# A change to a kernel

A Trainium2 kernel in raw Bass. Each change is traced through the code before it is run; then its result is given, and at the end why.

## The inputs

The reference program's inputs, by name, type and shape:

~~~text
x: float32 [8, 512, 256]
ctx_768: float32 [8, 1024, 192]
L0_xattn_w_q: float32 [256, 1024]
L0_xattn_w_kv: float32 [192, 2048]
L0_xattn_w_out: float32 [1024, 256]
L0_xattn_b_out: float32 [256]
L0_ffn_Wr: float32 [256, 8]
L0_ffn_br: float32 [8]
L0_ffn_W1: float32 [8, 256, 256]
L0_ffn_b1: float32 [8, 256]
L0_ffn_W2: float32 [8, 256, 256]
L0_ffn_b2: float32 [8, 256]
L1_xattn_q_w: float32 [256, 256]
L1_xattn_q_b: float32 [256]
L1_xattn_k_w: float32 [256, 192]
L1_xattn_k_b: float32 [256]
L1_xattn_v_w: float32 [256, 192]
L1_xattn_v_b: float32 [256]
L1_xattn_o_w: float32 [256, 256]
L1_xattn_o_b: float32 [256]
L1_ffn_W_in: float32 [256, 1024]
L1_ffn_b_in: float32 [1024]
L1_ffn_W_out: float32 [1024, 256]
L1_ffn_b_out: float32 [256]
~~~

## The kernel

This version passes the check below. Parts that the changes do not touch are left out, as marked.

~~~python
from contextlib import ExitStack
import concourse.bass as bass
from concourse import mybir
F32 = mybir.dt.float32
F32R = mybir.dt.float32r
I32 = mybir.dt.int32
U32 = mybir.dt.uint32
ALU = mybir.AluOpType
ACT = mybir.ActivationFunctionType
AX = mybir.AxisListType
P = 128
B, NQ, D = 8, 512, 256
NK, DC = 1024, 192
DC1 = DC - P
QT = NQ // P
KT = NK // P
DCH = D // P
EPS = 1e-5
H0, HD0 = 16, 64
NP = H0 // 2
SCALE0 = HD0 ** -0.5
MS = 4 * QT
# ... lines 23 to 26 left out
NG, GH = 4, 4
QD = 32
JQ = D // HD1
# ... lines 30 to 40 left out
        self.set = parity
        self.loads = b * (NP // 2) + half + 1
def pair(b, p):
    return Pair(b, p, p // 2, p % 2)
def pair_in_loop(b, h, u):
    return Pair(b, 2 * h + 1 + u, h + (u + 1) // 2, (1 + u) % 2)
def row_statistics(nc, dve, xb, stats, mv, veps, s_ln, before):
    for qt in range(QT):
        nc.vector.bn_stats(stats[:, qt, :], xb[qt]).then_inc(s_ln, 1)
    dve.wait_ge(s_ln, before + 4)
    nc.vector.memset(veps, 0.0).then_inc(s_ln, 1)
    for qt in range(QT):
        nc.vector.bn_aggr(mv[:, qt, :], stats[:, qt, :]).then_inc(s_ln, 1)
    dve.wait_ge(s_ln, before + 9)
    nc.vector.tensor_scalar(veps, mv[:, :, 1], EPS, None, ALU.add).then_inc(s_ln, 1)
def scale_rows(nc, dve, xb, mv, rstd, xn, s_rstd, count, s_done):
    dve.wait_ge(s_rstd, count)
    for qt in range(QT):
        nc.vector.tensor_scalar(xn[:, qt, :], xb[qt], mv[:, qt, 0:1], rstd[:, qt:qt + 1],
                                ALU.subtract, ALU.mult).then_inc(s_done, 1)
def normalise_rows(nc, dve, xb, stats, mv, veps, rstd, xn, s_ln, s_rstd, b, count):
    row_statistics(nc, dve, xb, stats, mv, veps[:], s_ln, 14 * b)
    scale_rows(nc, dve, xb, mv, rstd, xn, s_rstd, count, s_ln)
def first_attention(nc, ident, ones, mhalf, d, wk_parts, ctx_parts, x_next):
    with ExitStack() as ctx:
        def sb(name, shape, dt=F32):
            return ctx.enter_context(nc.sbuf_tensor("a0_" + name, shape, dt))
        def psum(name, shape):
# ... lines 69 to 77 stand in the diff
        wv = sb("wv", [P, 4, H0 * HD0], F32R)
        wq = sb("wq", [P, 2, DCH, P])
        wk = sb("wk", [P, 2, 4, P], F32R)
        wout = sb("wout", [P, NP, D])
        bout = sb("bout", [P, D])
        stats = sb("stats", [P, QT, 6])
        mv = sb("mv", [P, QT, 2])
        veps = sb("veps", [P, QT])
        rstd = sb("rstd", [P, QT])
        xn = sb("xn", [P, QT, D])
        xnT = sb("xnT", [P, DCH, NQ])
        v_all = sb("v_all", [P, KT, H0 * HD0])
        v_pair = sb("v_pair", [P, 2, KT, P])
        k_hh = sb("k_hh", [P, 2, 2, NK], F32R)
        k_lm = sb("k_lm", [P, 2, 2, NK], F32R)
# ... lines 93 to 102 stand in the diff
        ps_m = psum("m", [P, 2, 512])
        ps_o = psum("o", [P, NQ])
        ps_x = psum("x", [P, NQ])
        out_banks = [ps_o[:], ps_x[:], ps_m[:, 0, :], ps_m[:, 1, :]]
        s_first = sem("ident_and_first_x")
# ... lines 108 to 112 left out
        s_cl = sem("ctx_low")
        s_cs = sem("ctx_parts_stored")
        s_xin = sem("x_in")
        s_xres = sem("x_res")
# ... lines 117 to 119 left out
        s_w = [sem("w_loaded0"), sem("w_loaded1")]
        s_vp = [sem("v_pair0"), sem("v_pair1")]
        s_ln = sem("ln_steps")
        s_rstd = sem("rstd")
        s_bias = sem("bias_added")
        s_tr = sem("transposed")
        s_xnT = sem("xnT_ready")
        s_vps = sem("v_projected")
        s_va = sem("v_kept_by_act")
        s_vd = sem("v_kept_by_dve")
# ... lines 130 to 135 stand in the diff
        s_mrow = sem("max_rows")
        s_mkept = sem("max_rows_kept")
        s_qk = sem("scores")
        s_exp = sem("exp_done")
        s_pv = sem("pv_done")
        s_acc = sem("sums_added")
        s_sel = sem("selectors")
        s_oraw = sem("o_raw_kept")
        s_den = sem("den_done")
        s_rec = sem("recip_done")
        s_ot = sem("oT_ready")
# ... lines 147 to 153 stand in the diff
        def split_tasks():
            for raw, out in ((raw_v, wv), (raw_k, pieces_k)):
                yield raw[:, 0, :], out[:, 0, :], None, out[:, 1, :]
                yield raw[0:DC1, 1, :], out[0:DC1, 2, :], out[DC1:P, 2, :], out[0:DC1, 3, :]
        block = ctx.enter_context(nc.Block())
        @block.sync
# ... lines 160 to 182 stand in the diff
                sp.dma_start(ctx_raw[0:DC1, 1, :],
                             d["ctxT"][bass.ds(b, 1), P:DC, :].rearrange("a k n -> k (a n)")
                             ).then_inc(s_ctx, 16)
            def store(b):
                sp.wait_ge(s_x, QT * (b + 1))
# ... lines 188 to 197 stand in the diff
                                 part[:].bitcast(F32)).then_inc(s_cs, 16)
# ... lines 199 to 215 stand in the diff
            sp.dma_start(raw_k[:, 0, :].rearrange("p (a n) -> p a n", a=NP),
                         d["wk"][:, 0:P, :].rearrange("a k n -> k a n")).then_inc(s_raw, 16)
            sp.dma_start(raw_k[0:DC1, 1, :].rearrange("p (a n) -> p a n", a=NP),
                         d["wk"][:, P:DC, :].rearrange("a k n -> k a n")).then_inc(s_raw, 16)
            sp.dma_start(bout[:], d["bout"]).then_inc(s_const, 16)
# ... lines 221 to 233 stand in the diff
            batch(B - 1, False, True)
            store(B - 1)
            sp.wait_ge(s_xs, 16 * B)
            sp.wait_ge(s_cs, 48 * B)
        @block.tensor
        def _(pe):
            def turn_queries(b):
                pe.wait_ge(s_ln, 14 * (b + 1))
                for c in range(DCH):
                    for qt in range(QT):
                        mm = pe.transpose(ps_m[:, c, qt * P:(qt + 1) * P], xn[:, qt, c * P:(c + 1) * P],
# ... lines 245 to 251 stand in the diff
                    for context, piece, rows in ctx_weights:
                        mm = pe.matmul(ps_m[:, n, :], wk[0:rows, u, piece, :], context[:, keys],
                                       start=(piece == 0 and context is ctx_weights[0][0]), stop=(piece == 3))
                    mm.then_inc(s_kq, 1)
            def project_q(pr, before):
                u = pr.set
                if before is not None:
                    pe.wait_ge(s_rec, before.g + 1)
                pe.matmul(ps_x[:], wq[:, u, 0, :], xnT[:, 0, :], start=True, stop=False)
# ... lines 261 to 279 stand in the diff
                mm.then_inc(s_mrow, 1)
            def scores(pr, t, among=None):
# ... lines 282 to 288 stand in the diff
                    pe.matmul(ps_t[t % 2][:, hd, :], k_hh[:, u, hd, keys], q_hl[:, u, hd, :],
                              start=True, stop=False)
                if among is not None:
                    max_scores(*among)
                for hd in range(2):
                    if t == 0:
                        pe.wait_ge(s_mkept, 2 * pr.g + 1 + hd)
                    mm = pe.matmul(ps_t[t % 2][:, hd, :], k_lm[0:HD0 + 2, u, hd, keys],
                                   q_hm[0:HD0 + 2, u, hd, :], start=False, stop=True)
                mm.then_inc(s_qk, 1)
            def probs_v(pr, t):
                pe.wait_ge(s_exp, KT * pr.g + t + 1)
                for hd in range(2):
                    mm = pe.matmul(ps_o[hd * HD0:(hd + 1) * HD0, :],
                                   v_pair[:, pr.set, t, hd * HD0:(hd + 1) * HD0], prob[:, t % RING, hd, :],
                                   start=(t == 0), stop=(t == KT - 1))
                mm.then_inc(s_pv, 1)
            def denominators(pr):
# ... lines 307 to 322 stand in the diff
                if nx is not None:
                    project_k(nx)
                pe.wait_ge(s_vp[pr.set], 16 * pr.loads)
                pe.wait_ge(s_oraw, pr.g)
                probs_v(pr, 0)
                if nx is not None:
# ... lines 329 to 335 stand in the diff
                    if todo:
                        max_scores(*todo.pop(0))
                    if t + 1 < KT:
                        scores(pr, t + 1, todo.pop(0) if todo else None)
                    if todo:
                        max_scores(*todo.pop(0))
# ... lines 342 to 353 left out
            def project_out(b):
                pe.wait_ge(s_ot, NP * (b + 1))
# ... lines 356 to 361 left out
            def batch(b, last):
# ... lines 363 to 368 left out
                if last:
                    attend(pair(b, NP - 1), pair(b, NP - 2), None)
                    pe.wait_ge(s_rec, NP * b + NP - 1)
# ... lines 372 to 380 left out
            pe.sem_inc(s_pv, KT)
            pe.sem_inc(s_den, 2)
            pe.wait_ge(s_first, 32)
            turn_queries(0)
            pe.wait_ge(s_xnT, 1)
            pe.wait_ge(s_cl, 2)
            pe.wait_ge(s_wl, 2)
            first = pair(0, 0)
# ... lines 389 to 395 left out
            max_rows(first)
            pe.wait_ge(s_const, 32)
            pe.wait_ge(s_sel, 4)
            with pe.Fori(0, B - 1) as b:
# ... lines 400 to 402 left out
        def _(act):
            def exps(pr, t):
                act.wait_ge(s_qk, KT * pr.g + t + 1)
                act.wait_ge(s_pv, KT * (pr.g + 1) + t - RING + 1)
                act.wait_ge(s_acc, (KT - 1) * (pr.g + 1) + (max(t - RING, 1) if t >= RING else t - RING + 1))
# ... lines 408 to 434 stand in the diff
                    out, whole = ctx_high[:], ctx_raw[:, 0, :]
                else:
                    out, whole = ctx_tail[0:DC1, :], ctx_raw[0:DC1, 1, :]
                nc.scalar.copy(out, whole).then_inc(s_ch, 1)
            def attend(pr, nx, turned=None, split=None):
                for t in range(KT):
                    exps(pr, t)
                    if split is not None and t in (2, 7):
                        if t == 2:
                            act.wait_ge(s_kq, 3 * NP * split)
                            act.wait_ge(s_cs, 48 * split)
                        split_context_high(split, t // 7)
                    if nx is None:
                        continue
                    if t == 0 and turned is not None:
# ... lines 450 to 461 stand in the diff
            def keep_v(b, t):
                act.wait_ge(s_vps, KT * b + t + 1)
                nc.scalar.copy(v_all[:, t, :], ps_t[0][:].rearrange("p a n -> p (a n)")).then_inc(s_va, 1)
            def batch(b, last):
                attend(pair(b, 0), pair(b, 1))
                with act.Fori(0, NP // 2 - 2) as h:
                    for u in range(2):
                        attend(pair_in_loop(b, h, u), pair_in_loop(b, h, u + 1))
                attend(pair(b, NP - 3), pair(b, NP - 2))
                attend(pair(b, NP - 2), pair(b, NP - 1), split=None if last else b + 1)
                if last:
                    attend(pair(b, NP - 1), None)
# ... lines 474 to 479 left out
            act.wait_ge(s_first, 32)
            for hd in range(2):
                for u in range(2):
                    nc.scalar.mul(k_lm[HD0:HD0 + 2, u, hd, :],
                                  ident[HD0:HD0 + 2, HD0 + hd:HD0 + hd + 1].to_broadcast([2, NK]), -1.0
# ... lines 485 to 488 left out
            for whole, high, second, _low in split_tasks():
                nc.scalar.copy(high, whole).then_inc(s_wh, 1)
                if second is not None:
                    nc.scalar.copy(second, whole).then_inc(s_wh, 1)
            keep_turned(0)
            keep_v(0, 0)
# ... lines 495 to 507 stand in the diff
            batch(B - 1, True)
# ... lines 509 to 514 stand in the diff
                    low, whole, high = ctx_low[:], ctx_raw[:, 0, :], ctx_high[:]
                else:
# ... lines 517 to 533 stand in the diff
                nc.vector.tensor_reduce(mhalves[:, qt, hd, n:n + 1], ps_m[:, n, :],
                                        AX.X, ALU.max).then_inc(s_max, 1)
# ... lines 536 to 548 stand in the diff
                                        oT[:, bass.ds(pr.p, 1), :].rearrange("p a n -> p (a n)"),
# ... lines 550 to 556 stand in the diff
                    for c in range(MS):
                        if split is not None and c == MS // 2:
                            split_context_low(split, 0)
                        take_max(nx, c)
# ... lines 561 to 567 left out
            def batch(b, last):
                if not last:
                    dve.wait_ge(s_tr, b + 1)
                    dve.wait_ge(s_xin, 16 * (b + 1))
                    normalise_rows(nc, dve, rows, stats, mv, veps, rstd, xn, s_ln, s_rstd,
                                   b + 1, b + 2)
                attend(None, pair(b, 1))
                with dve.Fori(0, NP // 2 - 2) as h:
                    attend(pair_in_loop(b, h, -1), pair_in_loop(b, h, 1))
                    attend(pair_in_loop(b, h, 0), pair_in_loop(b, h, 2))
# ... lines 578 to 588 stand in the diff
                        keep_v(b + 1, t)
                dve.wait_ge(s_bias, b + 1)
                for qt in range(QT):
                    dve.wait_ge(s_out, QT * b + qt + 1)
# ... lines 593 to 599 stand in the diff
                dve.wait_ge(s_wh, n // 2 * 3 + n % 2 + 1)
                nc.vector.tensor_tensor(low, whole, high, ALU.subtract).then_inc(s_wl, 1)
            first = pair(0, 0)
            for t in range(KT):
                if t == KT // 2:
                    split_low(first)
                if t % 2:
                    keep_v(0, t)
                for c in FIRST_MAXIMA.get(t, []):
                    take_max(first, c)
            join_max(first)
            with dve.Fori(0, B - 1) as b:
                batch(b, False)
# ... lines 613 to 618 stand in the diff
            def add_bias(b):
# ... lines 620 to 631 stand in the diff
                                            prob[:, t % RING], ALU.add).then_inc(s_acc, 1)
            def batch(b, last):
                if not last:
# ... lines 635 to 643 stand in the diff
                batch(b, False)
            batch(B - 1, True)
def experts(nc, x_sb, ident, mhalf, d, x_before):
    with ExitStack() as ctx:
        def sb(name, shape, dt=F32):
            return ctx.enter_context(nc.sbuf_tensor("e_" + name, shape, dt))
        def psum(name, shape):
            return ctx.enter_context(nc.psum_tensor("e_" + name, shape, F32))
        def sem(name):
            return ctx.enter_context(nc.semaphore("e_" + name))
# ... lines 654 to 666 left out
        stats = sb("stats", [P, QT, 6])
        mv = sb("mv", [P, QT, 2])
        veps = sb("veps", [P, QT])
        rstd = sb("rstd", [P, QT])
        xn = sb("xn", [P, QT, D])
# ... lines 672 to 689 left out
        s_ln = sem("ln_steps")
        s_rstd = sem("rstd")
        s_tr = sem("transposed")
        s_xnT = sem("xnT_ready")
        s_w = [sem("w_loaded0"), sem("w_loaded1")]
# ... lines 695 to 701 left out
        def _(sp):
            x_view = x_before.rearrange("(t p) f -> p t f", p=P)
            sp.dma_start(x8[:], x_before.rearrange("(b q) f -> b q f", b=B)[:, 0, :]).then_inc(s_x8, 16)
            sp.dma_start(x_sb[:, 0:QT, :], x_view[:, 0:QT, :]).then_inc(s_x0, 16)
# ... lines 706 to 713 left out
            with sp.Fori(0, B // 2) as i:
                for u in range(2):
                    sp.wait_ge(s_x, QT * (2 * i + u))
                    for k in range(2):
# ... lines 718 to 720 left out
                        sp.dma_start(w1[:, u, k], d["w1"][one].rearrange("e (c k) n -> k (e c) n", k=P)
                                     ).then_inc(s_w[u], 16)
                        sp.dma_start(w2[:, u, k], d["w2"][one].rearrange("e (c k) n -> k (e c) n", k=P)
                                     ).then_inc(s_w[u], 16)
                        sp.dma_start(b1[:, u, k], d["b1"][one].rearrange("e p t -> p (e t)")
                                     ).then_inc(s_w[u], 16)
                        sp.dma_start(b2[:, u, k], d["b2"][one].rearrange("e p n -> p (e n)")
                                     ).then_inc(s_w[u], 16)
        @block.tensor
        def _(pe):
# ... lines 731 to 739 left out
            def turn_rows(b):
                pe.wait_ge(s_ln, 14 * (b + 1))
# ... lines 742 to 746 left out
            def two_batches(i, last):
                for u in range(2):
                    b = 2 * i + u
                    pe.wait_ge(s_xnT, b + 1)
                    pe.wait_ge(s_w[u], 128 * (i + 1))
# ... lines 752 to 776 left out
        def _(act):
            def keep_turned(b):
                act.wait_ge(s_tr, b + 1)
                nc.scalar.copy(xnT[:, :, bass.ds(b * NQ, NQ)], ps_tr[:]).then_inc(s_xnT, 1)
            def two_batches(i, last):
                for u in range(2):
                    b = 2 * i + u
                    for n in range(4):
                        act.wait_ge(s_h, 4 * b + n + 1)
                        if n == 0:
                            act.wait_ge(s_y, QT * b)
                            act.wait_ge(s_w[u], 128 * (i + 1))
# ... lines 789 to 797 left out
        def _(dve):
# ... lines 799 to 805 left out
            nc.vector.tensor_scalar(xn8[:], x8[:], mv8[:, 0:1], rs8[:], ALU.subtract, ALU.mult).then_inc(s_rt, 1)
# ... lines 807 to 836 left out
        def _(pool):
            pool.wait_ge(s_rt, 3)
            nc.gpsimd.tensor_tensor(rs8[:], ve8[:], mhalf[0:B, 0:1], ALU.pow).then_inc(s_rp, 1)
            def rstd_of(b):
                pool.wait_ge(s_ln, 14 * b + 10)
                nc.gpsimd.tensor_tensor(rstd[:], veps[:], mhalf[:, 0:QT], ALU.pow).then_inc(s_rstd, 1)
            def two_batches(i, last):
                for u in range(2):
# ... lines 845 to 847 left out
                    pool.wait_ge(s_w[u], 128 * (i + 1))
                    pool.wait_ge(s_ln, 14 * (b + 1))
# ... lines 850 to 856 left out
                    nc.gpsimd.tensor_tensor(xb, xb, bias[:].unsqueeze(1).to_broadcast([P, QT, D]),
                                            ALU.subtract).then_inc(s_bt, 1)
# ... lines 859 to 862 left out
def second_attention(nc, x_sb, ident, mhalf, d, ctx_parts, x_dram, spare, s_win, s_xs):
    with ExitStack() as ctx:
        def sb(name, shape, dt=F32):
            return ctx.enter_context(nc.sbuf_tensor("a1_" + name, shape, dt))
        def psum(name, shape):
            return ctx.enter_context(nc.psum_tensor("a1_" + name, shape, F32))
        def sem(name):
            return ctx.enter_context(nc.semaphore("a1_" + name))
# ... lines 871 to 873 left out
        ctx_tail = sb("ctx_tail", [P, NK], F32R)
        wqp = sb("wqp", [P, DCH, NG, P])
        wvp = sb("wvp", [P, 4, NG, P], F32R)
        wv = sb("wv", [P, 4, D], F32R)
# ... lines 878 to 882 left out
        stats = sb("stats", [P, QT, 6])
        mv = sb("mv", [P, QT, 2])
        veps = sb("veps", [P, QT])
        rstd = sb("rstd", [P, QT])
        xn = spare[:, 0:QT, :]
# ... lines 888 to 897 left out
        recip = sb("recip", [P, JQ])
# ... lines 899 to 903 left out
        ps_m = psum("m", [P, 2, 512])
        ps_o = psum("o", [P, NQ])
        ps_x = psum("x", [P, NQ])
# ... lines 907 to 912 left out
        s_ln = sem("ln_steps")
        s_rstd = sem("rstd")
# ... lines 915 to 919 left out
        s_kq = sem("vq_projected")
        s_hi = sem("vq_split_hi")
        s_lo = sem("vq_split_lo")
# ... lines 923 to 925 left out
        s_mx = sem("max_scores")
# ... lines 927 to 930 left out
        s_qk = sem("scores")
        s_exp = sem("exp_done")
        s_pv = sem("pv_done")
        s_oraw = sem("o_raw_kept")
        s_rec = sem("recip_done")
        s_on = sem("o_normalised")
        s_otr = sem("o_transposed")
        s_ot = sem("oT_ready")
# ... lines 939 to 941 left out
        CMB = 2 * QT * GH
# ... lines 943 to 954 left out
        def _(sp):
            sp.dma_start(raw_p[:, 0], d["v1_wp"][0:P].rearrange("p g n -> p (g n)")).then_inc(s_raw, 16)
            sp.dma_start(raw_p[0:DC1, 1], d["v1_wp"][P:DC].rearrange("p g n -> p (g n)")).then_inc(s_raw, 16)
            sp.dma_start(raw_v[:, 0], d["v1_w"][0:P]).then_inc(s_raw, 16)
            sp.dma_start(raw_v[0:DC1, 1], d["v1_w"][P:DC]).then_inc(s_raw, 16)
# ... lines 960 to 963 left out
            def stack(G, n, u, first=False):
                if first:
                    sp.wait_ge(s_lo, 3 * G + 3)
                else:
                    sp.wait_ge(s_mkept, 2 * G)
                for h in range(GH):
                    rows = slice(QD * h, QD * (h + 1))
                    for dst, src in ((0, vh), (1, vh), (2, vl)):
                        sp.dma_start(vs[QD * dst:QD * (dst + 1), u, h, :].bitcast(F32),
                                     src[rows, u, :].bitcast(F32)).then_inc(s_st[u], 16)
                    for dst, src in ((0, qh), (1, ql), (2, qh)):
                        sp.dma_start(qs[QD * dst:QD * (dst + 1), u, h, :].bitcast(F32),
                                     src[rows, u, :].bitcast(F32)).then_inc(s_st[u], 16)
            def load_context(b):
                for c, part in enumerate((ctx_high, ctx_low, ctx_tail)):
                    sp.dma_start(part[:].bitcast(F32),
                                 ctx_parts[bass.ds(b, 1), :, c, :].rearrange("a p k -> p (a k)")
                                 ).then_inc(s_ctx, 16)
            def batch(b, left):
                G = NG * b
                stack(G + 2, 2, 0)
                if left:
                    sp.wait_ge(s_kq, 3 * (G + 3) + 2)
# ... lines 987 to 991 left out
                else:
                    sp.wait_ge(s_kq, 3 * NG * B)
                    sp.dma_start(spare[:], d["winT"].rearrange("(t p) k -> p t k", p=P)).then_inc(s_win, 16)
                sp.wait_ge(s_x, QT * (b + 1))
                sp.dma_start(x_dram.rearrange("(t p) f -> p t f", p=P)[:, bass.ds(b * QT, QT), :],
                             x_sb[:, bass.ds(b * QT, QT), :]).then_inc(s_xs, 16)
# ... lines 998 to 1005 left out
        def _(pe):
            def turn_queries(b, c):
                pe.wait_ge(s_ln, 14 * (b + 1))
# ... lines 1009 to 1011 left out
            def project(G, n, c, between=None):
                if c > 0:
                    pe.wait_ge(s_lo, 3 * G + c)
                if c < 2:
# ... lines 1016 to 1021 left out
                    mm.then_inc(s_kq, 1)
                else:
# ... lines 1024 to 1026 left out
                    pe.matmul(ps_x[:], wqp[:, 1, n, :], xnT[:, 1, :], start=False, stop=True).then_inc(s_kq, 1)
            def max_scores(G, u, c):
                qt, h, k = c // (2 * GH), c // 2 % GH, c % 2
                if c == 0:
                    pe.wait_ge(s_hi, 3 * G + 3)
                if c >= 2:
                    pe.wait_ge(s_max, CMB * G + c - 1)
                rows = slice(QD * h, QD * (h + 1))
                pe.matmul(ps_m[:, k, :], qh[rows, u, qt * P:(qt + 1) * P], vh[rows, u, k * 512:(k + 1) * 512],
                          start=True, stop=True).then_inc(s_mx, 1)
# ... lines 1037 to 1042 left out
            def scores(G, u, t, j):
                keys = slice(t * P, (t + 1) * P)
                if t > 0:
                    pe.wait_ge(s_exp, 2 * KT * G + 2 * t + j - 1)
                else:
                    pe.wait_ge(s_mkept, 2 * G + 1 + j)
                for h in range(2):
                    mm = pe.matmul(ps_t[j][:, h, :], vs[:, u, 2 * j + h, keys], qs[:, u, 2 * j + h, :],
                                   start=True, stop=True)
                mm.then_inc(s_qk, 1)
            def probs_v(G, n, t):
# ... lines 1054 to 1057 left out
                mm.then_inc(s_pv, 1)
            def attend(b, n, left):
                G, u = NG * b + n, n % 2
                todo = list(range(CMB)) if n < NG - 1 or left else []
# ... lines 1062 to 1067 left out
                for t in range(KT):
# ... lines 1069 to 1076 left out
                    if t == 1:
                        pe.wait_ge(s_oraw, G)
# ... lines 1079 to 1082 left out
                    if ahead and n == 2 and t in (0, 2):
                        if t == 2:
                            pe.wait_ge(s_lo, 3 * (G + 2) + 1)
# ... lines 1086 to 1096 left out
                if n < NG - 1 or left:
                    if ahead:
                        pe.wait_ge(s_lo, 3 * (G + 3))
# ... lines 1100 to 1115 left out
            def batch(b, left):
# ... lines 1117 to 1127 left out
                pe.wait_ge(s_ot, b + 1)
# ... lines 1129 to 1134 left out
            pe.sem_inc(s_pv, KT)
# ... lines 1136 to 1145 left out
            for t in range(KT):
# ... lines 1147 to 1149 left out
                if t in (1, 3, 5):
                    pe.wait_ge(s_lo, 3 + t // 2)
                    project(1, 1, t // 2)
            pe.wait_ge(s_lo, 6)
# ... lines 1154 to 1161 left out
        def _(act):
            def exps(G, t, j):
                act.wait_ge(s_qk, 2 * KT * G + 2 * t + j + 1)
                act.wait_ge(s_pv, KT * (G + 1) + t - RB + 1)
                nc.scalar.activation(prob[:, t % RB, 2 * j:2 * j + 2, :], ps_t[j][:, :, :], ACT.Exp,
                                     scale=SCALE1).then_inc(s_exp, 1)
            def split_high(G, n, c):
                u = n % 2
                act.wait_ge(s_kq, 3 * G + c + 1)
                out = vh[:, u, c * 512:(c + 1) * 512] if c < 2 else qh[:, u, :]
                nc.scalar.activation(out, ps_x[:], ACT.Identity,
                                     bias=(bvp if c < 2 else bqp)[:, n:n + 1]).then_inc(s_hi, 1)
            def keep_turned(b, c):
                act.wait_ge(s_tr, DCH * b + c + 1)
                nc.scalar.copy(xnT[:, c, :].rearrange("p (j r) -> p r j", j=JQ),
                               ps_x[:].rearrange("p (r j) -> p r j", j=JQ)).then_inc(s_xnT, 1)
# ... lines 1178 to 1197 left out
            def batch(b, left):
# ... lines 1199 to 1201 left out
                nc.scalar.copy(oT[:], ps_m[:]).then_inc(s_ot, 1)
            act.wait_ge(s_raw, 64)
            for whole, high, second, _low in split_tasks():
                nc.scalar.copy(high, whole).then_inc(s_wh, 1)
                if second is not None:
                    nc.scalar.copy(second, whole).then_inc(s_wh, 1)
# ... lines 1208 to 1225 left out
        def _(dve):
            def rows_of(b):
                return [x_sb[:, bass.ds(b * QT + qt, 1), :].rearrange("p a f -> p (a f)") for qt in range(QT)]
            def split_low(G, n, c):
                u = n % 2
                dve.wait_ge(s_hi, 3 * G + c + 1)
                half = slice(c * 512, (c + 1) * 512)
                high, low = (vh[:, u, half], vl[:, u, half]) if c < 2 else (qh[:, u, :], ql[:, u, :])
                nc.vector.scalar_tensor_tensor(low, ps_x[:], (bvp if c < 2 else bqp)[:, n:n + 1], high,
                                               ALU.add, ALU.subtract).then_inc(s_lo, 1)
# ... lines 1236 to 1244 left out
            def keep_o(G):
                dve.wait_ge(s_pv, KT * (G + 2))
                dve.wait_ge(s_on, G)
                nc.vector.transpose(o_rows[:].rearrange("p j f -> p (j f)"), ps_o[:]).then_inc(s_oraw, 1)
# ... lines 1249 to 1338 left out
def quantised_layer(nc, ident, ones, mhalf, d, x_dram, out, spare, s_win, s_xs):
    x_view = x_dram.rearrange("(t p) f -> p t f", p=P)
    out_view = out.rearrange("(t p) f -> p t f", p=P)
    with ExitStack() as ctx:
        def sb(name, shape, dt=F32, to=ctx):
            return to.enter_context(nc.sbuf_tensor("f_" + name, shape, dt))
# ... lines 1345 to 1365 left out
        def psum(name, shape, to=ctx):
            return to.enter_context(nc.psum_tensor("f_" + name, shape, F32))
        def sem(name):
            return ctx.enter_context(nc.semaphore("f_" + name))
# ... lines 1370 to 1385 left out
        def whole_amax(block, key, cols, steps, turned):
            part, row, low, every, scale, inv = amax[key]
# ... lines 1388 to 1411 left out
        with ExitStack() as ab:
            win = sb("win", [P, DCH, FF], F32R, to=ab)
            xnT = sb("xnT", [P, DCH, B * NQ], to=ab)
            with ExitStack() as a:
                xt = hid[:, 0:2, :].rearrange("p a (t f) -> p (a t) f", f=D)
                xn = sb("xn", [P, 2, QT, D], to=a)
                stats = sb("stats", [P, 2, QT, 6], to=a)
                mv = sb("mv", [P, 2, QT, 2], to=a)
                veps = sb("veps", [P, 2, QT], to=a)
                rstd = sb("rstd", [P, 2, QT], to=a)
# ... lines 1422 to 1428 left out
                s_ln = sem("ln_steps")
                s_rstd = sem("rstd")
# ... lines 1431 to 1610 left out
        s_w = sem("h_whole")
# ... lines 1612 to 1741 left out
def build(nc, d, out):
    with ExitStack() as ctx:
        def sb(name, shape, to=ctx):
            return to.enter_context(nc.sbuf_tensor(name, shape, F32))
# ... lines 1746 to 1749 left out
        x_dram = nc.dram_tensor("x_between", (B * NQ, D), F32, kind="Internal").ap()
# ... lines 1751 to 1755 left out
        wk_parts = nc.dram_tensor("wk_parts", (NP, P, 4, P), F32, kind="Internal").ap()
# ... lines 1757 to 1767 left out
def layouts(x, ctx_768, L0_xattn_w_q, L0_xattn_w_kv, L0_xattn_w_out, L0_xattn_b_out,
# ... lines 1769 to 1773 left out
    rows = lambda v: c(np.broadcast_to(v, (P, v.shape[-1])))
# ... lines 1775 to 1819 left out
~~~

## The check

Each version is built for the chip and then run in the instruction-level simulator with its race detector on. The run must end, and the outputs must be finite and agree with the reference within bounds. A version can fail by a data race, a semaphore race, a deadlock, NaN or inf, wrong values, a read of memory that it has not written, or a refusal by the build. The simulator fills memory that was never written with NaN and refuses most reads of bytes that still belong to an earlier tile. The race detector takes semaphore waits and drains, with what follows from them, as order. Queue order serves between TensorE's matmuls and transposes, except in the row-tile case below; on another engine it does not order a compute instruction's write after an earlier compute instruction's read, whatever the distance. It also counts as data races, when nothing orders them, two engines on one PSUM bank and 32-partition quadrant, reads included; two matmuls from different row tiles of one tiling mode into one bank and quadrant; and two Pool instructions in which different Q7 cores both read or both write the same 16 partitions, the cores being counted from each operand's start partition. A wait on an engine's compute instruction covers its earlier compute instructions. Most reads of SBUF or PSUM bytes last written under another tensor's name are refused, padding included.

## Change 1, to the kernel above

~~~diff
--- before.py
+++ after.py
@@ -69,9 +69,9 @@
             return ctx.enter_context(nc.psum_tensor("a0_" + name, shape, F32))
         def sem(name):
             return ctx.enter_context(nc.semaphore("a0_" + name))
-        x_in = sb("x_in", [P, QT, D])
         x_res = sb("x_res", [P, QT, D])
         ctx_raw = sb("ctx_raw", [P, 2, NK])
+        x_in = ctx_raw[:, 1, :].rearrange("p (t f) -> p t f", f=D)
         ctx_high = sb("ctx_high", [P, NK], F32R)
         ctx_low = sb("ctx_low", [P, NK], F32R)
         ctx_tail = sb("ctx_tail", [P, NK], F32R)
@@ -93,10 +93,14 @@
         q_hl = sb("q_hl", [P, 2, 2, NQ], F32R)
         q_hm = sb("q_hm", [P, 2, 2, NQ], F32R)
         prob = sb("prob", [P, RING, 2, NQ])
-        prob_sum = sb("prob_sum", [P, 2, 2, NQ])
+        prob_sum = sb("prob_sum", [P, 2, NQ])
         o_raw = sb("o_raw", [P, NQ])
         recip = sb("recip", [P, NQ])
         oT = sb("oT", [P, NP, NQ])
+        kh_n = sb("kh_n", [P, NK], F32R)
+        kl_n = sb("kl_n", [P, NK], F32R)
+        ql_n = sb("ql_n", [P, NQ], F32R)
+        qz = sb("qz", [P, 2, NQ], F32R)
         mhalves = sb("mhalves", [P, QT, 2, 2])
         mcol = sb("mcol", [P, 2, QT, 2])
         ps_t = [psum(f"t{i}", [P, 2, NQ]) for i in range(2)]
@@ -130,6 +134,8 @@
         s_kq = sem("kq_projected")
         s_hi = sem("kq_split_hi")
         s_lo = sem("kq_split_lo")
+        s_stk = sem("kq_stacked")
+        s_zero = sem("zero_fills")
         s_mx = sem("max_scores")
         s_max = sem("max_taken")
         s_mcol = sem("max_of_halves")
@@ -147,7 +153,9 @@
         s_out = sem("out_projected")
         s_x = sem("x_updated")
         ctx_weights = ((ctx_high[:], 0, P), (ctx_low[:], 0, P), (ctx_high[:], 1, P),
-                       (ctx_tail[:], 2, P), (ctx_tail[0:DC1], 3, DC1))
+                       (ctx_tail[:], 2, P), (ctx_tail[:], 3, P))
+        ZEROS = 3
+        STACKS = 16 * 12
         raw_v = oT[:, 0:4, :].rearrange("p (c a) n -> p c (a n)", c=2)
         raw_k = oT[:, 4:8, :].rearrange("p (c a) n -> p c (a n)", c=2)
         pieces_k = k_hh[:].rearrange("p u h k -> p (u h) k")
@@ -160,23 +168,40 @@
         def _(sp):
             x_view = d["x"].rearrange("(t p) f -> p t f", p=P)
             x_out = x_next.rearrange("(t p) f -> p t f", p=P)
-            sp.dma_start(x_in[:], x_view[:, 0:QT, :]).then_inc(s_first, 16)
+            sp.dma_start(x_res[:], x_view[:, 0:QT, :]).then_inc(s_first, 16)
             sp.dma_start(ident[:], d["ident"]).then_inc(s_first, 16)
             def load_w(pr, col):
                 u = pr.set
                 sp.dma_start(wq[:, u], d["wq"][bass.ds(col, 1)].rearrange("a (c k) n -> k (a c) n", k=P)
                              ).then_inc(s_w[u], 16)
-                sp.dma_start(wk[:, u, 0:3, :].bitcast(F32),
-                             wk_parts[bass.ds(col, 1), :, 0:3, :].rearrange("a p c n -> p (a c) n")
+                sp.dma_start(wk[:, u, :, :].bitcast(F32),
+                             wk_parts[bass.ds(col, 1), :, :, :].rearrange("a p c n -> p (a c) n")
                              ).then_inc(s_w[u], 16)
-                sp.dma_start(wk[0:DC1, u, 3, :].bitcast(F32),
-                             wk_parts[bass.ds(col, 1), 0:DC1, 3, :].rearrange("a p n -> p (a n)")
-                             ).then_inc(s_w[u], 16)
-            def load_next(nx):
+            def load_weights(nx):
                 sp.wait_ge(s_kq, 3 * nx.g - 3)
                 load_w(nx, nx.p)
+            def load_values(nx):
                 sp.wait_ge(s_pv, KT * nx.g)
                 sp.dma_start(v_pair[:, nx.set], v_all[:, :, bass.ds(nx.p * P, P)]).then_inc(s_vp[nx.set], 16)
+            def stack(nx):
+                u = nx.set
+                heads = (slice(0, HD0), slice(HD0, P))
+                def move(dst, src):
+                    sp.dma_start(dst.bitcast(F32), src.bitcast(F32)).then_inc(s_stk, 16)
+                sp.wait_ge(s_hi, 3 * nx.g + 1)
+                for hd in range(2):
+                    move(k_hh[heads[0], u, hd, :], kh_n[heads[hd], :])
+                    move(k_hh[heads[1], u, hd, :], kh_n[heads[hd], :])
+                sp.wait_ge(s_hi, 3 * nx.g + 3)
+                for hd in range(2):
+                    move(q_hl[heads[0], u, hd, :], qz[heads[hd], hd, :])
+                    move(q_hm[heads[0], u, hd, :], qz[heads[hd], hd, :])
+                sp.wait_ge(s_lo, 3 * nx.g + 1)
+                for hd in range(2):
+                    move(k_lm[heads[0], u, hd, :], kl_n[heads[hd], :])
+                sp.wait_ge(s_lo, 3 * nx.g + 3)
+                for hd in range(2):
+                    move(q_hl[heads[1], u, hd, :], ql_n[heads[hd], :])
             def load_context(b):
                 sp.dma_start(ctx_raw[:, 0, :], d["ctxT"][bass.ds(b, 1), 0:P, :].rearrange("a k n -> k (a n)")
                              ).then_inc(s_ctx, 16)
@@ -188,10 +213,8 @@
                 sp.dma_start(x_out[:, bass.ds(b * QT, QT), :], x_res[:]).then_inc(s_xs, 16)
             def batch(b, first, last):
                 if not last:
-                    sp.wait_ge(s_ln, 14 * (b + 1))
+                    sp.wait_ge(s_cl, 2 * (b + 1))
                     sp.dma_start(x_in[:], x_view[:, bass.ds((b + 1) * QT, QT), :]).then_inc(s_xin, 16)
-                    sp.wait_ge(s_cl, 2 * (b + 1))
-                    load_context(b + 1)
                 sp.wait_ge(s_cl, 2 * (b + 1))
                 for c, part in enumerate((ctx_high, ctx_low, ctx_tail)):
                     sp.dma_start(ctx_parts[bass.ds(b, 1), :, c, :].rearrange("a p k -> p (a k)"),
@@ -199,17 +222,32 @@
                 sp.wait_ge(s_va, KT // 2 * (b + 1))
                 sp.wait_ge(s_vd, KT // 2 * (b + 1))
                 sp.dma_start(v_pair[:, 0], v_all[:, :, 0:P]).then_inc(s_vp[0], 16)
-                load_next(pair(b, 1))
+                load_weights(pair(b, 1))
+                load_values(pair(b, 1))
                 if not first:
                     store(b - 1)
                     sp.wait_ge(s_xs, 16 * b)
                 sp.dma_start(x_res[:], x_view[:, bass.ds(b * QT, QT), :]).then_inc(s_xres, 16)
-                with sp.Fori(0, NP // 2 - 1) as h:
-                    load_next(pair_in_loop(b, h, 1))
-                    load_next(pair_in_loop(b, h, 2))
                 if not last:
-                    sp.wait_ge(s_kq, 3 * NP * (b + 1))
+                    sp.wait_ge(s_ln, 14 * (b + 2))
+                    load_context(b + 1)
+                load_weights(pair(b, 2))
+                stack(pair(b, 1))
+                load_values(pair(b, 2))
+                with sp.Fori(0, NP // 2 - 2) as h:
+                    for v in range(2):
+                        load_weights(pair_in_loop(b, h, v + 2))
+                        stack(pair_in_loop(b, h, v + 1))
+                        load_values(pair_in_loop(b, h, v + 2))
+                load_weights(pair(b, NP - 1))
+                stack(pair(b, NP - 2))
+                load_values(pair(b, NP - 1))
+                if not last:
+                    sp.wait_ge(s_kq, 3 * (NP * (b + 1) - 1))
                     load_w(pair(b + 1, 0), 0)
+                stack(pair(b, NP - 1))
+                if not last:
+                    stack(pair(b + 1, 0))
             load_context(0)
             sp.dma_start(raw_v[:, 0, :], d["wv"][0:P, :]).then_inc(s_raw, 16)
             sp.dma_start(raw_v[0:DC1, 1, :], d["wv"][P:DC, :]).then_inc(s_raw, 16)
@@ -221,13 +259,14 @@
             sp.dma_start(wout[:], d["wout"].rearrange("(h p) f -> p h f", p=P)).then_inc(s_const, 16)
             sp.wait_ge(s_wh, 6)
             sp.wait_ge(s_wl, 4)
+            sp.wait_ge(s_zero, ZEROS)
             for c in range(4):
-                rows = P if c < 3 else DC1
-                sp.dma_start(wk_parts[:, 0:rows, c, :].rearrange("a p n -> p a n"),
-                             pieces_k[0:rows, c, :].bitcast(F32).rearrange("p (a n) -> p a n", a=NP)
+                sp.dma_start(wk_parts[:, :, c, :].rearrange("a p n -> p a n"),
+                             pieces_k[:, c, :].bitcast(F32).rearrange("p (a n) -> p a n", a=NP)
                              ).then_inc(s_ws, 16)
             sp.wait_ge(s_ws, 64)
             load_w(pair(0, 0), 0)
+            stack(pair(0, 0))
             batch(0, True, False)
             with sp.Fori(1, B - 1) as b:
                 batch(b, False, False)
@@ -245,7 +284,7 @@
                                           ident[:])
                 mm.then_inc(s_tr, 1)
             def project_k(pr):
-                pe.wait_ge(s_w[pr.set], 48 * pr.loads)
+                pe.wait_ge(s_w[pr.set], 32 * pr.loads)
                 u = pr.set
                 for n in range(2):
                     keys = slice(n * 512, (n + 1) * 512)
@@ -261,19 +300,16 @@
                 pe.matmul(ps_x[:], wq[:, u, 1, :], xnT[:, 1, :], start=False, stop=True).then_inc(s_kq, 1)
             def max_scores(pr, c):
                 hd, qt, n = c // (MS // 2), c // 2 % QT, c % 2
-                u = pr.set
                 if c == 0:
-                    pe.wait_ge(s_lo, 4 * pr.g + 2)
-                    pe.wait_ge(s_hi, 8 * pr.g + 4)
+                    pe.wait_ge(s_lo, 3 * pr.g + 1)
+                    pe.wait_ge(s_hi, 3 * pr.g + 3)
                 elif c >= 2:
                     pe.wait_ge(s_max, MS * pr.g + c - 1)
-                if c == MS // 2:
-                    pe.wait_ge(s_hi, 8 * pr.g + 5)
-                pe.matmul(ps_m[:, n, :], q_hl[0:HD0, u, hd, qt * P:(qt + 1) * P],
-                          k_hh[0:HD0, u, hd, n * 512:(n + 1) * 512], start=True, stop=True).then_inc(s_mx, 1)
+                pe.matmul(ps_m[:, n, :], qz[:, hd, qt * P:(qt + 1) * P],
+                          kh_n[:, n * 512:(n + 1) * 512], start=True, stop=True).then_inc(s_mx, 1)
             def max_rows(pr):
                 pe.wait_ge(s_mcol, pr.g + 1)
-                pe.wait_ge(s_lo, 4 * pr.g + 4)
+                pe.wait_ge(s_lo, 3 * pr.g + 3)
                 for qt in range(QT):
                     mm = pe.matmul(ps_x[HD0:HD0 + 2, qt * P:(qt + 1) * P], mcol[:, pr.set, qt, :],
                                    ident[:], start=True, stop=True)
@@ -282,7 +318,7 @@
                 u = pr.set
                 keys = slice(t * P, (t + 1) * P)
                 if t == 0:
-                    pe.wait_ge(s_hi, 8 * pr.g + 8)
+                    pe.wait_ge(s_stk, STACKS * (pr.g + 1))
                 if t >= 2:
                     pe.wait_ge(s_exp, KT * pr.g + t - 1)
                 for hd in range(2):
@@ -307,16 +343,16 @@
                 pe.wait_ge(s_acc, (KT - 1) * (pr.g + 2))
                 for hd in range(2):
                     mm = pe.matmul(ps_x[hd * HD0:(hd + 1) * HD0, :], ones[:, 0:HD0],
-                                   prob_sum[:, pr.set, hd, :], start=True, stop=True)
+                                   prob_sum[:, hd, :], start=True, stop=True)
                 mm.then_inc(s_den, 1)
             def attend(pr, before, nx, turned=None):
-                steps = {2: [0, 1], 3: [2, 3, 4], 4: [5, 6, 7], 5: [8, 9, 10], 6: [11, 12, 13, 14], 7: [15]}
+                steps = {2: [0, 1], 3: [2, 3, 4], 4: [5, 6, 7, 8], 5: [9, 10, 11, 12], 6: [13, 14, 15]}
                 scores(pr, 0)
                 if turned is not None:
                     turn_queries(turned)
+                scores(pr, 1)
                 if before is not None:
                     denominators(before)
-                scores(pr, 1)
                 if turned is not None:
                     pe.wait_ge(s_xnT, turned + 1)
                     pe.wait_ge(s_cl, 2 * (turned + 1))
@@ -329,7 +365,7 @@
                     project_q(nx, before)
                 for t in range(1, KT):
                     todo = [(nx, c) for c in steps.get(t, [])] if nx is not None else []
-                    if len(todo) > 2 or t == KT - 1 and todo:
+                    if len(todo) > 2:
                         max_scores(*todo.pop(0))
                     if t > 1:
                         probs_v(pr, t - 1)
@@ -408,27 +444,20 @@
                 nc.scalar.activation(prob[:, t % RING], ps_t[t % 2][:, :, :], ACT.Exp,
                                      scale=SCALE0).then_inc(s_exp, 1)
             def split_high(nx):
-                u = nx.set
                 act.wait_ge(s_kq, 3 * nx.g + 2)
+                nc.scalar.copy(kh_n[:], ps_m[:].rearrange("p a n -> p (a n)")).then_inc(s_hi, 1)
+                act.wait_ge(s_kq, 3 * nx.g + 3)
                 for hd in range(2):
                     rows = slice(hd * HD0, (hd + 1) * HD0)
-                    nc.scalar.copy(k_hh[rows, u, hd, :], ps_m[rows, :, :].rearrange("p a n -> p (a n)")).then_inc(s_hi, 1)
-                act.wait_ge(s_kq, 3 * nx.g + 3)
-                for hd in range(2):
-                    nc.scalar.copy(q_hl[0:HD0, u, hd, :], ps_x[hd * HD0:(hd + 1) * HD0, :]).then_inc(s_hi, 1)
-            def stack_k_high(nx, hd):
-                u = nx.set
-                act.wait_ge(s_hi, 8 * nx.g + 1 + hd)
-                nc.scalar.copy(k_hh[(1 - hd) * HD0:(2 - hd) * HD0, u, hd, :],
-                               k_hh[hd * HD0:(hd + 1) * HD0, u, hd, :]).then_inc(s_hi, 1)
-            def stack_q_high(nx, hd):
-                u = nx.set
-                act.wait_ge(s_hi, 8 * nx.g + 3 + hd)
-                nc.scalar.copy(q_hm[0:HD0, u, hd, :], q_hl[0:HD0, u, hd, :]).then_inc(s_hi, 1)
+                    nc.scalar.copy(qz[rows, hd, :], ps_x[rows, :]).then_inc(s_hi, 1)
             def keep_max_rows(nx):
                 act.wait_ge(s_mrow, nx.g + 1)
                 for hd in range(2):
                     nc.scalar.copy(q_hm[HD0:HD0 + 2, nx.set, hd, :], ps_x[HD0:HD0 + 2, :]).then_inc(s_mkept, 1)
+            def keep_o(pr):
+                act.wait_ge(s_pv, KT * (pr.g + 2))
+                act.wait_ge(s_ot, pr.g)
+                nc.scalar.copy(o_raw[:], ps_o[:]).then_inc(s_oraw, 1)
             def split_context_high(b, c):
                 act.wait_ge(s_ctx, 32 * (b + 1))
                 if c == 0:
@@ -450,12 +479,9 @@
                         keep_turned(turned)
                     if t == 1:
                         split_high(nx)
-                    if t in (3, 4):
-                        stack_k_high(nx, 4 - t)
-                    if t in (5, 6):
-                        stack_q_high(nx, t - 5)
                 if nx is not None:
                     keep_max_rows(nx)
+                keep_o(pr)
             def keep_turned(b):
                 act.wait_ge(s_tr, b + 1)
                 nc.scalar.copy(xnT[:], ps_m[:]).then_inc(s_xnT, 1)
@@ -495,13 +521,10 @@
             keep_v(0, 2)
             act.wait_ge(s_ws, 64)
             first = pair(0, 0)
+            act.wait_ge(s_zero, ZEROS)
             split_high(first)
             keep_v(0, 4)
-            stack_k_high(first, 1)
             keep_v(0, 6)
-            stack_k_high(first, 0)
-            for hd in range(2):
-                stack_q_high(first, hd)
             keep_max_rows(first)
             with act.Fori(0, B - 1) as b:
                 batch(b, False)
@@ -509,6 +532,7 @@
         @block.vector
         def _(dve):
             rows = [x_in[:, qt, :] for qt in range(QT)]
+            first_rows = [x_res[:, qt, :] for qt in range(QT)]
             def split_context_low(b, c):
                 dve.wait_ge(s_ch, 2 * b + c + 1)
                 if c == 0:
@@ -517,17 +541,14 @@
                     low, whole, high = ctx_tail[DC1:P, :], ctx_raw[0:DC1, 1, :], ctx_tail[0:DC1, :]
                 nc.vector.tensor_tensor(low, whole, high, ALU.subtract).then_inc(s_cl, 1)
             def split_low(nx):
-                u = nx.set
+                dve.wait_ge(s_hi, 3 * nx.g + 1)
+                nc.vector.tensor_tensor(kl_n[:], ps_m[:].rearrange("p a n -> p (a n)"), kh_n[:],
+                                        ALU.subtract).then_inc(s_lo, 1)
                 for hd in range(2):
-                    dve.wait_ge(s_hi, 8 * nx.g + 1 + hd)
+                    dve.wait_ge(s_hi, 3 * nx.g + 2 + hd)
                     rows = slice(hd * HD0, (hd + 1) * HD0)
-                    nc.vector.tensor_tensor(k_lm[0:HD0, u, hd, :],
-                                            ps_m[rows, :, :].rearrange("p a n -> p (a n)"),
-                                            k_hh[rows, u, hd, :], ALU.subtract).then_inc(s_lo, 1)
-                for hd in range(2):
-                    dve.wait_ge(s_hi, 8 * nx.g + 3 + hd)
-                    nc.vector.tensor_tensor(q_hl[HD0:P, u, hd, :], ps_x[hd * HD0:(hd + 1) * HD0, :],
-                                            q_hl[0:HD0, u, hd, :], ALU.subtract).then_inc(s_lo, 1)
+                    nc.vector.tensor_tensor(ql_n[rows, :], ps_x[rows, :], qz[rows, hd, :],
+                                            ALU.subtract).then_inc(s_lo, 1)
             def take_max(nx, c):
                 dve.wait_ge(s_mx, MS * nx.g + c + 1)
                 hd, qt, n = c // (MS // 2), c // 2 % QT, c % 2
@@ -536,13 +557,11 @@
             def join_max(nx):
                 dve.wait_ge(s_max, MS * (nx.g + 1))
                 nc.vector.tensor_reduce(mcol[:, nx.set], mhalves[:], AX.X, ALU.max).then_inc(s_mcol, 1)
-            def keep_o(pr):
-                dve.wait_ge(s_pv, KT * (pr.g + 2))
+            def invert(pr):
+                dve.wait_ge(s_den, pr.g + 3)
                 dve.wait_ge(s_ot, pr.g)
-                nc.vector.tensor_copy(o_raw[:], ps_o[:]).then_inc(s_oraw, 1)
+                nc.vector.reciprocal(recip[:], ps_x[:]).then_inc(s_rec, 1)
             def normalise(pr):
-                dve.wait_ge(s_den, pr.g + 3)
-                nc.vector.reciprocal(recip[:], ps_x[:]).then_inc(s_rec, 1)
                 dve.wait_ge(s_rec, pr.g + 1)
                 dve.wait_ge(s_oraw, pr.g + 1)
                 nc.vector.tensor_tensor(oT[:, pr.p, :] if isinstance(pr.p, int) else
@@ -550,7 +569,7 @@
                                         o_raw[:], recip[:], ALU.mult).then_inc(s_ot, 1)
             def attend(before, nx, split=None):
                 if before is not None:
-                    keep_o(before)
+                    invert(before)
                     normalise(before)
                 if nx is not None:
                     split_low(nx)
@@ -578,11 +597,11 @@
                 attend(pair(b, NP - 4), pair(b, NP - 2))
                 attend(pair(b, NP - 3), pair(b, NP - 1), split=None if last else b + 1)
                 attend(pair(b, NP - 2), None if last else pair(b + 1, 0))
-                keep_o(pair(b, NP - 1))
                 if not last:
                     dve.wait_ge(s_vp[0], 16 * (NP // 2) * (b + 1))
                     dve.wait_ge(s_vp[1], 16 * (NP // 2) * (b + 1))
                     keep_v(b + 1, 1)
+                invert(pair(b, NP - 1))
                 normalise(pair(b, NP - 1))
                 if not last:
                     for t in range(3, KT, 2):
@@ -593,7 +612,7 @@
                     nc.vector.tensor_tensor(x_res[:, qt, :], out_banks[qt][:, 0:D], x_res[:, qt, :], ALU.add
                                             ).then_inc(s_x, 1)
             dve.wait_ge(s_first, 32)
-            normalise_rows(nc, dve, rows, stats, mv, veps, rstd, xn, s_ln, s_rstd, 0, 1)
+            normalise_rows(nc, dve, first_rows, stats, mv, veps, rstd, xn, s_ln, s_rstd, 0, 1)
             for c in range(2):
                 split_context_low(0, c)
             for n, (whole, high, _second, low) in enumerate(split_tasks()):
@@ -613,6 +632,10 @@
             batch(B - 1, True)
         @block.gpsimd
         def _(pool):
+            for n, part in enumerate((wv[DC1:P, 3, :], pieces_k[DC1:P, 3, :], qz[:])):
+                if n:
+                    pool.wait_ge(s_zero, n)
+                nc.gpsimd.memset(part.bitcast(F32), 0.0).then_inc(s_zero, 1)
             def rstd_of(b):
                 pool.wait_ge(s_ln, 14 * b + 10)
                 nc.gpsimd.tensor_tensor(rstd[:], veps[:], mhalf[:, 0:QT], ALU.pow).then_inc(s_rstd, 1)
@@ -620,12 +643,12 @@
                 pool.wait_ge(s_xres, 16 * (b + 1))
                 nc.gpsimd.tensor_tensor(x_res[:], x_res[:], bout[:].unsqueeze(1).to_broadcast([P, QT, D]),
                                         ALU.add).then_inc(s_bias, 1)
-            def add_probs(g, u):
-                acc = prob_sum[:, u]
+            def add_probs(g):
+                acc = prob_sum[:]
                 for t in range(1, KT):
                     pool.wait_ge(s_exp, KT * g + t + 1)
                     if t == 1:
-                        pool.wait_ge(s_den, g + 1)
+                        pool.wait_ge(s_den, g + 2)
                     else:
                         pool.wait_ge(s_acc, (KT - 1) * (g + 1) + t - 1)
                     nc.gpsimd.tensor_tensor(acc, prob[:, (t - 1) % RING] if t == 1 else acc,
@@ -635,9 +658,10 @@
                     rstd_of(b + 1)
                 with pool.Fori(0, NP // 2) as h:
                     for u in range(2):
-                        add_probs(b * NP + 2 * h + u, u)
+                        add_probs(b * NP + 2 * h + u)
                 add_bias(b)
             pool.sem_inc(s_acc, KT - 1)
+            pool.wait_ge(s_zero, ZEROS)
             rstd_of(0)
             pool.wait_ge(s_const, 32)
             with pool.Fori(0, B - 1) as b:
~~~

### Trace

**Step 1. The hunks, in order.**
- `x_in` becomes a view of `ctx_raw[:, 1, :]`.
- `prob_sum` loses its parity dimension; `kh_n`, `kl_n`, `ql_n`, `qz` are added.
- Semaphores `s_stk`, `s_zero` are added.
- The last `ctx_weights` entry becomes 128 rows; `STACKS` = 192.
- SP: the first x goes to `x_res`, `load_w` has two DMAs, `stack` has twelve, the batch order is rebuilt, and `wk_parts` is stored over all rows.
- PE: `s_w` waits use 32, `max_scores` reads `qz` and `kh_n`, `scores` waits on `s_stk`, `scores(pr, 1)` precedes `denominators`, and the maxima schedule changes.
- ACT: three `s_hi` per pair; the stack copies go; `keep_o` arrives.
- DVE: three `s_lo` per pair; `invert` splits from `normalise`.
- Pool: three memsets, one `prob_sum`, wait `s_den, g + 2`.

**Step 2. Does SBUF still hold it?** In KiB per partition: x_res 4, ctx_raw 8, three context parts 12, wv 16, wq 2, wk 4, wout 8, bout 1, xn 4, xnT 4, v_all 32, v_pair 8, k_hh 16, k_lm 16, q_hl 8, q_hm 8, prob_sum 4, o_raw 2, recip 2, oT 16, new tensors 4+4+2+4. That is 189 without `prob`. RING is not printed; at 4, `prob` is 16, making 205, or 209920 bytes. Small tensors add 288, giving 210208. A 128-column `ident` and `ones` would add 1024, giving 211232 plus a little `mhalf`. The Trainium skill's SBUF page gives about 208 KiB usable, 212992 bytes. It fits narrowly; the outer allocations are left out, so some doubt stays.

**Step 3. Can `x_in` overwrite live context?** SP waits `s_cl, 2 * (b + 1)` before writing x of b+1. The second low split reads `ctx_raw[0:DC1, 1]` and itself waited for ACT's high copy, so both readers are done. In return `load_context(b + 1)` waits `s_ln, 14 * (b + 2)`. At b=0 that is 28, the end of `scale_rows` for batch 1, the last reader of `x_in`. DVE reaches it at the top of `batch(0)`, needing only `s_tr`, `s_xin` and Pool's rstd. The x DMA is issued earlier on SP, so there is no cycle. Batch 0 itself reads `x_res`; its reload follows `s_cl` ≥ 2, which DVE raises after normalising.

**Step 4. Who zeroes rows 64..127 of piece 3 before PE reads them?** The V projection now reads `wv[DC1:P, 3]`, and no PE wait on `s_zero` is printed. Yet `turn_queries(0)` waits `s_ln` ≥ 14, whose last four increments follow `s_rstd` ≥ 1, and Pool reaches `rstd_of(0)` only after `pool.wait_ge(s_zero, ZEROS)`. The chain holds. For K, SP waits `s_zero` before storing `pieces_k`, and `load_w` brings all 128 rows. Zero times finite `ctx_tail` rows adds nothing. ACT waits `s_zero` before it writes `qz`.

**Step 5. Are the stacked operands complete and right?** Each pair issues 4 + 4 + 2 + 2 = 12 moves, 192 increments. `k_hh` holds kh twice, `q_hl` holds qh over ql, and `k_lm[0:64]` with `q_hm[0:64]` holds kl and qh; rows 64 and 65 remain ACT's. The product is kh·qh + kh·ql + kl·qh plus the max row. Could increments of pair g+1 meet the wait for g? `stack(g+1)` waits `s_hi` ≥ 3(g+1)+1, raised in ACT's `attend(g)` after `exps(g, 0)`, whose score followed the full 192(g+1). They cannot.

**Step 6. The staging buffers have one copy; what guards reuse?** ACT rewrites `kh_n` for g+1 after PE's `project_k(g+1)`. PE had waited `s_stk` for g, so the DMA reads are complete. The maxima matmuls of g are earlier on PE, and DVE's reads are covered by `s_lo` ≥ 3g+3 in `max_rows`. `qz` follows the same path. DVE rewrites `kl_n` and `ql_n` only after waits on `s_hi`, which inherit that chain. The target set of `k_hh`, `k_lm` and `q_hl` was last read by `scores(g-1, …)`, before `project_k(g+1)`.

**Step 7. PSUM.** ACT reads `ps_m`, then DVE does after 3g+1 while ACT is on `ps_x`. For hd=0 DVE reads `ps_x` rows 0..63 after 3g+2 while ACT reads rows 64..127: other quadrants. `max_scores` c=0 waits `s_lo` 3g+1, so `ps_m` is free. Every subtraction has only one PSUM input.

**Step 8. Does moving `scores(pr, 1)` lose an order?** `denominators` waited `s_acc` for all of the previous pair, which covered exp 7 reading `ps_t[1]`. Now that wait comes later. However, `scores(pr, 0)` waits `s_mkept` 2g+2, and ACT runs `keep_max_rows` after its loop of eight exps. A wait on a compute instruction covers the engine's earlier compute instructions, so exp 7 is complete. The first pair of a batch has no `before`, so its order did not move.

**Step 9. One `prob_sum`.** Pool's first add of g waits `s_den` ≥ g+2. With PE's two initial increments that is `denominators(g-1)`. For g=1, PE needs 14 `s_acc` increments beyond none of pair 1's own: 7 initial and 7 of pair 0. PE runs it after `scores(1, 1)`, so Pool, blocked after exp(1,1), is released. At a batch end `denominators` of pair 7 lies in left-out PE lines, but DVE's `invert` requires it.

**Step 10. `keep_o` on ACT.** It waits for all P·V of g and `s_ot` ≥ g, so `normalise(g-1)` has read `o_raw`. DVE's `normalise(g-1)` depends on `denominators(g-1)`, early in PE's `attend(g)`. ACT keeps the max rows first, so PE's next scores are not held back. The placement of `probs_v(pr, 7)` is left out. `recip` is protected by `invert`'s `s_ot` wait.

**Step 11. SP order.** Weight loads wait 3(g−1) projections: g=3 needs pairs 0 and 1. Loop h=0 loads 3, 4 and stacks 2, 3; h=1 loads 5, 6 and stacks 4, 5. The tail loads 7, stacks 6, loads values 7, then loads the next batch's pair 0 after 3(NP(b+1)−1), when set 0's pair 6 is consumed. Values of g wait for P·V through g−2, after `stack(g-1)` is issued. Each stack precedes the P·V it enables. `s_w` rises 32 per load, matching PE.

**Step 12. Maxima schedule.** 2+3+4+4+3 = 16. Steps with four pop before P·V, after it, inside scores and at the end, so all are issued by t=6.

**Step 13. Weighing.** No fault followed from any printed line. The riskiest access is PE's read of the zeroed `wv` rows, closed by `pool.wait_ge(s_zero, ZEROS)` before `rstd_of(0)`; next come the reused `ps_t[1]`, closed by `s_mkept`, and the narrow space total. The forecast is a pass.

Verdict before the run: it passes the check (chance of passing: 83 in 100).

### Result

The version passed the check. It also gave the right result on a Trainium2 chip.

## Why change 1 passed

A near version failed with a data race:

~~~text
RaceCondition: Serialization hazard (Pool instruction with Q7 core 0 writing SBUF partitions 64-79 then Pool instruction with Q7 core 4 writing SBUF partitions 64-79): the earlier instruction is Pool instruction #6 and engine Pool is only synchronized with Pool instructions through #4 when the current instruction issues; two Q7 cores both reading, or both writing, the same 16 SBUF partitions at the same time can corrupt data and hang the Pool engine (seen on trn2 hardware). Make the Pool engine wait for the earlier instruction's completion before it issues the current one.
Earlier instruction:
[cut]
~~~

From that version to this one:

~~~diff
--- before.py
+++ after.py
@@ -633,5 +633,7 @@
         @block.gpsimd
         def _(pool):
-            for part in (wv[DC1:P, 3, :], pieces_k[DC1:P, 3, :], qz[:]):
+            for n, part in enumerate((wv[DC1:P, 3, :], pieces_k[DC1:P, 3, :], qz[:])):
+                if n:
+                    pool.wait_ge(s_zero, n)
                 nc.gpsimd.memset(part.bitcast(F32), 0.0).then_inc(s_zero, 1)
             def rstd_of(b):
@@ -660,4 +662,5 @@
                 add_bias(b)
             pool.sem_inc(s_acc, KT - 1)
+            pool.wait_ge(s_zero, ZEROS)
             rstd_of(0)
             pool.wait_ge(s_const, 32)
~~~

The easiest place to break was the three Pool memsets. `DC1` is 64, so `wv[DC1:P, 3, :]` and `pieces_k[DC1:P, 3, :]` start at partition 64, and `qz[:]` starts at 0. In a Pool compute instruction the Q7 cores are counted from the operand's start partition. Core 0 therefore writes 64-79 in the first two memsets, and core 4 writes them in the third. The tensors differ, but the partitions are the same. The rule comes from the message and the stated check.

The line that keeps it right is `pool.wait_ge(s_zero, n)`: with n = 2 both earlier memsets are complete before the `qz` one issues. The near version lacked it. Its message gives core 0 then core 4 on 64-79, with Pool synchronised only through #4 while #6 is outstanding. The part shown prints no operands, so #6 is likely the `pieces_k` memset and the current one the `qz` memset. The first two share a start, so that pair has no core mismatch.

The added `pool.wait_ge(s_zero, ZEROS)` completes all three before `rstd_of(0)`. Through `s_rstd` and `s_ln` the zeroed `wv` rows are also ordered before PE's reads, since `s_rstd` is raised by a Pool compute instruction issued after the memsets. Restoring only one of the two waits was not run.

The trace in hindsight. The forecast was right, but the trace never tested the three memsets against each other by Q7 core, where the near version failed. Step 4 came closest: it used the `ZEROS` wait to order the fills before PE and did not look at the start partitions 64, 64 and 0.

Recounts agree: 12 moves and 192 increments, 16 maxima, 14 `s_acc` for the first `denominators`, 189 KiB before `prob`.

Step 2 rested on a guessed `RING` and unseen outer allocations; the pass settles that the kernel fits. Step 8's "first pair of a batch has no `before`" and steps 9 and 10 rested partly on left-out PE lines; the pass settles those orders for the checker, and the chip gave the right result.

To carry over. When a change adds Pool instructions whose operands start at different partitions, work out which Q7 core handles each 16 partitions, counted from each start, and look for a Pool wait or an explicit drain between any two in which different cores both read or both write the same 16 partitions, even when the tensors are different.
